# A change to a kernel

A Trainium2 kernel in raw Bass. Each change is traced through the code before it is run; then its result is given, and at the end why.

## The inputs

The reference program's inputs, by name, type and shape:

~~~text
x: float32 [16, 256, 2048]
ctx_4096: float32 [16, 256, 2048]
L0_ffn_W: float32 [2048, 2048]
L0_ffn_b: float32 [2048]
L0_ffn_A: float32 [64, 2048]
L0_ffn_B: float32 [2048, 64]
L0_ffn_gate_w: float32 [4, 2048]
L0_ffn_gate_b: float32 [4]
L1_xattn_conv_w: float32 [1, 2, 7]
L1_xattn_bn_gamma: float32 [1]
L1_xattn_bn_beta: float32 [1]
L1_ffn_router_weight: float32 [64, 2048]
L1_ffn_router_bias: float32 [64]
L1_ffn_expert_bias: float32 [64, 2048]
~~~

## The kernel

This version passes the check below. Parts that the changes do not touch are left out, as marked.

~~~python
import math
import numpy as np
import concourse.bass as bass
from concourse import mybir
from concourse.alu_op_type import AluOpType as ALU
from contextlib import ExitStack
FP32 = mybir.dt.float32
FP16 = mybir.dt.float16
BF16 = mybir.dt.bfloat16
UINT8 = mybir.dt.uint8
ACT = mybir.ActivationFunctionType
AX = mybir.AxisListType
# ... lines 13 to 40 left out
def counted(eng, n):
    return n if isinstance(n, int) else eng.snap(eng.to_reg(n))
def attention_phase(nc, x, ctx, xT, dft, x1, x1_squares, wT, w_rows, w_split, w_sums, w_cols, ctx_pairs, x_first, c_first, ident, vl, v_twice, last_squares, x_in2, c_in2, sums_out):
    NB, L, D = x.shape
    TT = L // P
    CW = 512
# ... lines 47 to 61 left out
    pb = lambda name, shape: stack.enter_context(nc.psum_tensor(name, shape, FP32))
# ... lines 63 to 66 left out
    with stack:
# ... lines 68 to 70 left out
        not_slot0 = sb("not_slot0", [P, 1])
# ... lines 72 to 78 left out
        kf = [sb(f"kf{i}", [P, 3, CW]) for i in range(2)]
        vf = [sb(f"vf{i}", [P, 3, CW]) for i in range(2)]
        pq, pe_, po_ = (sb(n, [P, 4, CW]) for n in ("prod_q", "prod_e", "prod_o"))
# ... lines 82 to 103 left out
        bx, by, bz, bu = (pb(n, [P, 2, 512]) for n in ("bx", "by", "bz", "bu"))
# ... lines 105 to 115 left out
        k_part, k_sb, v_sb, c_sb, wb_sb, fold_ok, e_sb = map(sem, (
            "k_part", "k_sb", "v_sb", "c_sb", "wb_sb", "w_folded", "e_sb"))
        p_mul, p_sum, top_a, top_cut, top_b, nmax_ok, w_cut, w_rec, ze_mul, ze_sum, zo_mul, zo_sum, odd_sb, apart_ok, joined_ok, x1_sum = map(sem, (
            "p_mul", "p_sum", "top_a", "top_cut", "top_b", "nmax_ok", "w_cut", "w_rec", "ze_mul", "ze_sum", "zo_mul", "zo_sum", "odd_sb", "apart_ok", "joined_ok", "x1_sum"))
# ... lines 120 to 144 left out
        def _(sp):
# ... lines 146 to 168 left out
            def step(it, k):
# ... lines 170 to 194 left out
                if h is not None:
                    kk = k - AFTER_I
                    s, c, bb = kk % 2, kk % CH, kk // CH
                    pair = counted(sp, it + bb // 2)
                    sp.wait_ge(x1_sum, CT * (h + 1))
                    sp.dma_start(x1[bass.ds(pair, 1), :, c * CT:(c + 1) * CT, bb % 2 * L:(bb % 2 + 1) * L].rearrange("a p j t -> p (a j) t"), xo[s][:]).then_inc(x1_out[s], 16)
# ... lines 201 to 218 left out
        def _(pool):
            pool.memset(not_slot0[:], 1.0).then_inc(const_set, 1)
            pool.memset(eps[:], EPS).then_inc(const_set, 1)
            pool.wait_ge(const_set, 2)
            pool.memset(not_slot0[0:1, :], 0.0).then_inc(const_set, 1)
            def add(out, products, added):
                v = products[:].rearrange("p (c w) n -> p c w n", w=2)
# ... lines 226 to 271 left out
            def spectrum_sum(it, k):
# ... lines 273 to 277 left out
                for a in range(2):
                    pool.wait_ge(p_mul, 2 * h + a + 1)
                    pool.tensor_tensor(pf[(k - AFTER_F) % 2][:, a, :], pq[:, 2 * a, :], pq[:, 2 * a + 1, :], ALU.add).then_inc(p_sum, 1)
# ... lines 281 to 323 left out
        def _(pe):
# ... lines 325 to 329 left out
            def step(it, k):
# ... lines 331 to 333 left out
                if f is not None:
# ... lines 335 to 338 left out
                    folded(bx, m_e, xe[kk % 2], q_mm)
# ... lines 340 to 342 left out
                    elif f == 1:
                        pe.wait_ge(k_sb, 1)
                    folded(by, m_e, ce[kk % 2], k_mm)
# ... lines 346 to 348 left out
                    elif f == 1:
# ... lines 350 to 362 left out
                if t is not None:
# ... lines 364 to 369 left out
                    for a in range(TT):
                        for j in range(CT):
                            mm = pe.transpose(by[:, a, j * P:(j + 1) * P], wk[s][:, j, a * P:(a + 1) * P], ident[:])
                    mm.then_inc(t_mm, 1)
                if f is not None:
                    s = (k - AFTER_F) % 2
                    pe.wait_ge(p_sum, 2 * f + 2)
                    pe.wait_ge(p_mul, 2 * (f + 1))
                    for j in range(CT):
                        for a in range(TT):
                            mm = pe.matmul(bx[:, j // 2, (j % 2) * L:(j % 2 + 1) * L], pf[s][:, a, j * P:(j + 1) * P], m_ic[:, a, :], start=a == 0, stop=a == TT - 1)
                        if j % 2:
                            mm.then_inc(c_mm, 1)
                if t is not None:
                    pe.wait_ge(fold_ok, 2 * (t + 1))
                    folded(by, m_e, we, we_mm)
# ... lines 386 to 392 left out
        def _(act):
            act.wait_ge(const_set, 3)
            def normalize(it, k):
# ... lines 396 to 401 left out
                for a in range(TT):
                    tile = xn[(kk // CH) % 2][:, a, c * CW:(c + 1) * CW]
                    act.activation(tile, tile, ACT.Identity, bias=nmr[:, a:a + 1], scale=rstd[:, a:a + 1]).then_inc(x_normed, 1)
            def split_step(it, k):
# ... lines 406 to 410 left out
                act.activation(w[:], w[:], ACT.Copy, scale=W_SCALE, accum_out=wcol[:, h:h + 1] if isinstance(h, int) else wcol[:, bass.ds(h, 1)]).then_inc(w_scaled, 1)
# ... lines 412 to 414 left out
                act.activation(wp[(k - 1) % 2][:, :, 0, :], w[:].rearrange("p (j n) -> p j n", n=P), ACT.Copy).then_inc(w_hi, 1)
            def last_rows(it, k):
# ... lines 417 to 425 left out
                act.activation(vl2[s][:], vl[s][:], ACT.Copy, scale=2.0).then_inc(vl2_ok, 1)
            def mean(it, k, a):
# ... lines 428 to 435 left out
                act.activation(xn[slot][:, a, :], xn[slot][:, a, :], ACT.Copy, accum_out=total[:, a:a + 1]).then_inc(ln_sum, 1)
                if a == TT - 1:
# ... lines 438 to 440 left out
                    act.activation(negative[:], total[:], ACT.Copy, scale=-1.0 / D).then_inc(ln_mean, 1)
# ... lines 442 to 454 left out
            def correlations(f, half):
# ... lines 456 to 458 left out
                act.activation(co[f % 2][:, 2 * half:2 * half + 2, :].rearrange("p j t -> p (j t)"), bx[:, half, :], ACT.Copy).then_inc(c_sb, 1)
            def step(it, k):
                f = chunk(it, k, AFTER_F)
                g = chunk(it, k, AFTER_I)
                t = chunk(it, k, AFTER_T)
                normalize(it, k)
                last_rows(it, k)
                split_step(it, k)
                mean(it, k, 1)
                squares(it, k, 1)
                if f is not None:
                    s = (k - AFTER_F) % 2
                    act.wait_ge(k_mm, f + 1)
                    if least(f, 2):
                        act.wait_ge(ze_mul, 2 * (f - 1))
                    act.activation(kf[s][:, 0, :], by[:, 0, :], ACT.Copy).then_inc(k_part, 1)
                    act.activation(kf[s][:, 2, :], by[:, 0, :], ACT.Copy, scale=-1.0).then_inc(k_part, 1)
                    act.activation(kf[s][:, 1, :], by[:, 1, :], ACT.Copy, scale=not_slot0[:]).then_inc(k_part, 1)
                    act.wait_ge(k_part, 3 * f + 3)
                    act.activation(kf[s][0:1, 2, :], by[0:1, 1, :], ACT.Copy).then_inc(k_sb, 1)
                if f is not None:
                    s = (k - AFTER_F) % 2
                    act.wait_ge(v_mm, f + 1)
                    if least(f, 2):
                        act.wait_ge(zo_mul, 2 * (f - 1))
                    act.activation(vf[s][:, 0:2, :], bz[:], ACT.Copy)
                    act.activation(vf[s][:, 2, :], bz[:, 0, :], ACT.Copy, scale=-1.0).then_inc(v_sb, 1)
                if t is not None:
                    s = (k - AFTER_T) % 2
                    act.wait_ge(top_b, CT * (t + 1))
                    act.activation(nmax[s][:], top[s][:, :, 0], ACT.Copy, scale=-1.0).then_inc(nmax_ok, 1)
# ... lines 490 to 496 left out
                if g is not None:
# ... lines 498 to 503 left out
                    act.activation(xo[s][:, :, 0:P - 1], bu[:].rearrange("p b (h t) -> p (b h) t", h=2)[:, :, 0:P - 1], ACT.Copy).then_inc(odd_sb, 1)
# ... lines 505 to 507 left out
                if h is not None:
                    w = wn[(k - 1) % 2]
                    act.wait_ge(wn_in[(k - 1) % 2], 16 * (h // 2 + 1))
                    act.activation(w[:], w[:], ACT.Copy, scale=W_SCALE, accum_out=wrow[:, h:h + 1]).then_inc(w_summed, 1)
                if t is not None:
# ... lines 513 to 515 left out
                    act.activation(wb[:], by[:, 1, :], ACT.Copy).then_inc(wb_sb, 1)
                b = batch(it, k - 3)
                if b is not None:
                    act.wait_ge(ln_mv, b + 1)
                    act.activation(std[:], var[:], ACT.Sqrt, bias=eps[:], scale=1.0 / D).then_inc(ln_std, 1)
# ... lines 521 to 530 left out
        def _(dve):
            dve.wait_ge(consts_in, 16 * N_CONST)
            def products(src, spectrum, out, mul):
                dve.tensor_tensor(out[:, 0:2, :], src, spectrum[:, 0:2, :], ALU.mult).then_inc(mul, 1)
                dve.tensor_tensor(out[:, 2:4, :], src, spectrum[:, 1:3, :], ALU.mult).then_inc(mul, 1)
# ... lines 536 to 559 left out
            def step(it, k):
# ... lines 561 to 563 left out
                if g is not None:
                    dve.wait_ge(wo_mm, g + 1)
                    if least(g, 1):
                        dve.wait_ge(zo_sum, g)
                    products(bz[:], vf[(k - AFTER_I) % 2], po_, zo_mul)
                scales(it, k)
                if t is not None:
                    s = (k - AFTER_T) % 2
                    cut_first(t, (2, 3))
                    for j in range(CT):
                        n_ready = counted(dve, CT * t + j + 1)
                        dve.wait_ge(consts_in, 16 * N_CONST)
                        dve.wait_ge(top_cut, n_ready)
                        dve.max(top[s][:, j, 8:16], wk[s][:, j, :]).then_inc(top_b, 1)
# ... lines 578 to 589 stand in the diff
                        dve.wait_ge(e_sb, CT * t + j - j % 2 + 2)
                        dve.scalar_tensor_tensor(wk[s][:, j, :], co[s][:, j, :], top[s][:, j, TOPK - 1:TOPK], bz[:, j // 2, (j % 2) * L:(j % 2 + 1) * L], ALU.is_ge, ALU.mult, accum_out=wsum[:, j:j + 1]).then_inc(w_cut, 1)
                    dve.wait_ge(w_cut, CT * (t + 1))
                    if least(t, 2):
                        dve.wait_ge(x1_sum, CT * (t - 1))
                    dve.reciprocal(wrec[s][:], wsum[:]).then_inc(w_rec, 1)
                variance(it, k)
                if g is not None:
                    kk = k - AFTER_I
                    s = kk % 2
# ... lines 600 to 614 left out
                if t is not None:
# ... lines 616 to 619 left out
                    dve.tensor_tensor(we[:, 0, :], by[:, 0, :], wb[:], ALU.add).then_inc(fold_ok, 1)
                    dve.tensor_tensor(we[:, 1, :], by[:, 0, :], wb[:], ALU.subtract).then_inc(fold_ok, 1)
# ... lines 622 to 631 left out
                if t is not None:
# ... lines 633 to 636 left out
                    products(by[:], kf[s], pe_, ze_mul)
# ... lines 638 to 640 left out
def ffn_phase(nc, x1, x1_squares, w_split, w_sums, w_cols, loraT, bias, gateT, gate_b, ctxT, ident_d, xn3, rows3, masks, feat, keep, bad, flag, gate_tiles, gate_in, conv_w, gamma, beta, x_first, c_first, x_in_first, c_in, sums_out):
    NPAIR, _, KT, T = x1.shape
    L = T // 2
    D = KT * P
    OT = KT
    R = loraT.shape[0]
    OG = w_split.shape[1]
# ... lines 648 to 657 left out
    GT, GU = 4, 8
# ... lines 659 to 679 left out
    with stack:
# ... lines 681 to 697 left out
        aug_a, aug_b = sb("aug_a", [P, OT * P], FP16), sb("aug_b", [P, OT * P], FP16)
        gh, gl = sb("gh", [P, KT, GC], FP16), sb("gl", [P, KT, GC], FP16)
        gmean = sb("gmean", [P, GC])
        wc = sb("w_cols_in", [P, KT // 2, OT // OG, 2])
        wcs, wsum = sb("w_sums_in", [P, OT, w_sums.shape[1] // OT]), sb("w_sums_col", [P, OT])
# ... lines 703 to 705 left out
        bcol = sb("bcol", [P, OT])
# ... lines 707 to 735 left out
        (k_in, spread_ok, wcs_ok, wsum_mm, cw_ok, gsum_mm, gmean_ok, gc_ok, g_hi, g_lo, bs_ok, bs_mm, bsum_ok, aug_hi, s_hi, aug_ok, id_ok, r_in, k_set, hi_ok, lo_ok, low2_ok, sq_ok, part_ok, sqsum_ok, fold_ok,
         g_mm, gsb_ok, t_mm, tok_ok, var2_ok, std2, rt_ok, rb_mm, r2_ok, sc_ok, low_ok, ready_ok, low_t, arhs_ok, w_used, out_mm, ev_ok, x2_ok,
         st3_mm, std3, r3t_ok, rb3_mm, r3_ok, xn3_ok, cmax_ok, smax_ok, csum_ok, xsum_ok,
         feat_ok, row_out, flag_mm, flag_ok, bn_ok, std_ok, guess_ok, off_ok, sign_ok, fin_ok, cut_ok, top_ok, kth_ok, mask_ok, bad_ok) = map(sem, (
             "k2_in", "w_sums_spread", "w_sums_ok", "w_sums_mm", "w_cols_ok", "gsum_mm", "gmean_ok", "g_centred", "g_hi", "g_lo", "lora_sum_ok", "lora_sum_mm", "lora_sums_ok", "aug_hi", "s_hi", "aug_ok", "ident16_ok", "red2_in", "k2_set", "x_hi", "x_lo", "x_lo2", "sq_ok", "part_ok", "sqsum_ok", "sq_fold",
             "g_mm", "gates_sb_ok", "tokens_mm", "token_ok", "var2_ok", "std2", "rstd2_ok", "r2_mm", "r2_ok", "sc_ok", "low_ok", "arhs_ready", "low_t", "arhs_ok", "w_used", "out_mm", "ev_ok", "x2_ok",
             "st3_mm", "std3", "rstd3_ok", "r3_mm", "r3_ok", "xn3_ok", "cmax_ok", "smax_ok", "csum_ok", "xsum_ok",
             "feat_ok", "row_out", "flag_mm", "flag_ok", "bn_ok", "std_ok", "guess_ok", "off_ok", "sign_ok", "fin_ok", "cut_ok", "top_ok", "kth_ok", "mask_ok", "bad_ok"))
        again = []
        block = stack.enter_context(nc.Block())
        SC_STEPS = 6
        N_IN = 128
        N_SET = 7 + WINDOW
        TOKENS = 15
        NORM3 = {2 + 2 * c: c for c in range(NCH)}
        FEAT = 4
        POOL_LOW = 2
# ... lines 753 to 767 stand in the diff
        is_last = lambda i: isinstance(i, int) and i == NPAIR - 1
        ended = lambda i: isinstance(i, int) and i == NPAIR
        def mask_steps(i, s, u, o):
            if first(i) and o in (1, 4):
                return (i, s, u, BEFORE + o + (o > 1)), (i, s, u, BEFORE + o + (o > 1) + 1)
            if first(i) and o < AHEAD:
                return (i, s, u, BEFORE + o + (o > 1) + (o > 4)),
            if o < KT - AHEAD:
                return (i, s, u, o + AHEAD),
            if not is_last(i) or o < KT - AHEAD + GT:
# ... lines 778 to 782 left out
        def _(sp):
            def load_w(o, c):
                n = (WQ * o + c) % WR
                sp.dma_start(ws[n][:].rearrange("p k a n -> p (k a n)"), w_split[o // OG, o % OG, :, c * CK:(c + 1) * CK, :, :].rearrange("p k a n -> p (k a n)")).then_inc(w_in[n], 16)
# ... lines 787 to 789 left out
            sp.dma_start(wc[:], w_cols.rearrange("p (i c j) -> p i c j", c=OT // OG, j=2)).then_inc(k_in, 16)
            sp.dma_start(wcs[:], w_sums.rearrange("p (o q) -> p o q", o=OT)).then_inc(k_in, 16)
            sp.dma_start(bcol[:], bias).then_inc(k_in, 16)
            sp.dma_start(ident[:], ident_d).then_inc(k_in, 16)
            for h in range(2):
                sp.dma_start(xr[1][h * R:(h + 1) * R, OT // OG:2 * OT // OG, :], loraT.rearrange("r (c n) -> r c n", n=T)).then_inc(k_in, 16)
# ... lines 796 to 799 left out
            def pair(i, s, u):
                for o in range(OT):
                    if o == 8 and not is_last(i):
                        sp.wait_ge(t_mm, i + 1)
                        if isinstance(i, int) and i == NPAIR - 2:
                            sp.wait_ge(sums_out[1], 16 * NPAIR)
                        sp.dma_start(red2[:], x1_squares[bass.ds(i + 1, 1), :, :].rearrange("a p t -> p (a t)")).then_inc(r_in, 16)
                    for c in range(WQ):
                        n = WQ * o + c
                        if n >= WR or not first(i):
                            sp.wait_ge(w_used, WQ * OT * i + n - WR + 1)
                            load_w(o, c)
# ... lines 812 to 819 left out
            pairs(sp, pair, tail)
        @block.gpsimd
        def _(pool):
# ... lines 823 to 864 left out
            def pair(i, s, u):
                for o in range(OT):
                    if o == 12 and not is_last(i):
                        low_part(i + 1, 1 - s)
                    norm3(i, 1 - s, o)
                    for im, _, _, om in mask_steps(i, s, u, o):
                        if (om >= GT or not first(im)) and om % GT >= 2:
                            load_next(im, om)
            pairs(pool, pair, lambda i, s, u: None)
        @block.tensor
        def _(pe):
            def setup():
# ... lines 877 to 882 left out
                pe.wait_ge(spread_ok, OT // OG)
                for c in range(OT // OG):
                    pe.matmul(w_rows[c][:], ones[:], xr[1][:, c, :], start=True, stop=True).then_inc(wsum_mm, 1)
                pe.wait_ge(bs_ok, 3)
                pe.matmul(ps_r[:, 0:R], ones[0:R, :], bsd[:], start=True, stop=True)
                pe.matmul(ps_r[:, R:R + 1], ones[:], bcs[:], start=True, stop=True).then_inc(bs_mm, 1)
            def main(i, o, between={}):
                b = o % RING
                def arrived(c):
                    n = WQ * o + c
                    pe.wait_ge(w_in[n % WR], 16 * (WQ * OT // WR) * i + 16 * (n // WR + 1))
                def product(k, a, x, start):
# ... lines 895 to 900 stand in the diff
                            arrived(k // CK)
                            pe.wait_ge(hi_ok, NCH * i + k // CK + 1)
                        product(k, 0, xh, k == 0)
                        product(k, 1, xh, False)
                    for k in range(KT):
                        c = k // CK
                        if k % CK == 0 and c >= POOL_LOW:
                            pe.wait_ge(low2_ok, (NCH - POOL_LOW) * i + c - POOL_LOW + 1)
                        elif k % CK == 0:
                            pe.wait_ge(lo_ok, POOL_LOW * i + c + 1)
# ... lines 911 to 914 left out
                    for k in range(KT):
                        if k in between:
                            between[k]()
                        if k % CK == 0:
                            arrived(k // CK)
                        for a, x in ((0, xh), (1, xh), (0, xl)):
                            mm = product(k, a, x, k == 0 and a == 0 and x is xh)
                        if k % CK == CK - 1:
                            mm.then_inc(w_used, 1)
            def correct(i, s, o):
# ... lines 925 to 930 stand in the diff
                pe.matmul(acc[o % RING][:], aug_b[:, o * P:(o + 1) * P], ar_b[:], start=False, stop=True).then_inc(out_mm, 1)
# ... lines 932 to 938 stand in the diff
                    for x, g in ((xh, gh), (xh, gl), (xl, gh)):
                        mm = pe.matmul(ps_g[0:GC, :], g[:, k, :], x[:, k, :], start=k == 0 and x is xh and g is gh, stop=k == KT - 1 and x is xl)
                mm.then_inc(g_mm, 1)
            def tokens(i):
                n_gates, n_used = counted(pe, i + 1), counted(pe, i)
                pe.wait_ge(r_in, 16 * (i + 1))
                pe.wait_ge(k_set, N_SET)
                pe.wait_ge(gsb_ok, n_gates)
                if first(i):
                    pe.wait_ge(gmean_ok, 1)
                else:
                    pe.wait_ge(k_set, N_SET)
                    pe.wait_ge(ready_ok, n_used)
                for q in range(QT):
                    pe.transpose(raw[:, q, :], gsb[:, q * P:(q + 1) * P], ident[0:GC, 0:GC])
                for q in range(QT):
                    mm = pe.matmul(sq2[:, q:q + 1], red2[:, q * P:(q + 1) * P], ones[:, 0:1], start=True, stop=True)
                mm.then_inc(t_mm, 1)
# ... lines 957 to 960 left out
            def corrections(i):
                pe.wait_ge(rt_ok, i + 1)
                if first(i):
                    pe.wait_ge(bsum_ok, 2)
                elif least(i, 2):
                    pe.wait_ge(r3_ok, i - 1)
                rows(rt, rb_mm)
                pe.wait_ge(ready_ok, i + 1)
                if first(i):
                    pe.wait_ge(id_ok, 1)
                for q in range(QT):
                    pe.matmul(ps_g[:, q * P:(q + 1) * P], ta[:, q, :, :].rearrange("p w r -> p (w r)"), ident16[:], start=True, stop=True)
                for q in range(QT):
                    mm = pe.matmul(ps_b[:, q * P:(q + 1) * P], tb[:, q, :], ident16[:], start=True, stop=True)
                mm.then_inc(low_t, 1)
# ... lines 976 to 994 left out
            def pair(i, s, u):
                for o in range(OT):
                    if o == LAG + 1:
                        main(i, o, {5 + 3 * first(i): lambda: corrections(i), 11 + 3 * first(i): lambda: correct(i, s, 0)})
                    elif o == LAG and first(i):
                        main(i, o, {8: lambda: tokens(i)})
                    else:
                        main(i, o)
                    if o == 0 and first(i):
                        setup()
                    if o == first(i):
                        gates(i)
                    if o == 1 and not first(i):
                        tokens(i)
                    for done in range(1 if o == LAG + 1 else o, o + 1 if o > LAG else 0):
                        correct(i, s, done)
                    if o == LAG + 1 and not first(i):
                        stats3(i)
                    if o == LAG + 2 and not first(i):
                        rows3_(i)
# ... lines 1015 to 1020 left out
            pairs(pe, pair, tail)
        @block.scalar
        def _(act):
            lora = xr[1][:, OT // OG:2 * OT // OG, :].rearrange("p c n -> p (c n)")
# ... lines 1025 to 1030 left out
            def high(i, s, n_in):
                for c in range(NCH):
                    k = slice(c * CK, (c + 1) * CK)
                    if not first(i):
                        act.wait_ge(w_used, WQ * OT * i - WQ + c + 1)
                    act.wait_ge(x_in[s][c], n_in)
                    act.activation(xh[:, k, :], xr[s][:, k, :], ACT.Copy).then_inc(hi_ok, 1)
            def gates(i):
# ... lines 1039 to 1041 left out
                act.activation(gsb[:], ps_g[0:GC, :], ACT.Copy, scale=1.0 / W_SCALE).then_inc(gsb_ok, 1)
            def deviation2(i):
                act.wait_ge(var2_ok, i + 1)
                if not first(i):
                    act.wait_ge(ready_ok, i)
                act.activation(std[:], v2[:], ACT.Sqrt, bias=eps[:]).then_inc(std2, 1)
            def corrections(i):
                act.wait_ge(rb_mm, i + 1)
                if not first(i):
                    act.wait_ge(x2_ok, OT * i)
                act.activation(r2[:], ps_r[:], ACT.Copy, scale=1.0 / W_SCALE).then_inc(r2_ok, 1)
                act.wait_ge(low_t, i + 1)
                if not first(i):
                    act.wait_ge(out_mm, OT * i)
                act.activation(ar_a[:], ps_g[:], ACT.Copy).then_inc(arhs_ok, 1)
                act.activation(ar_b[:], ps_b[:], ACT.Copy).then_inc(arhs_ok, 1)
            def deviation3(i):
# ... lines 1059 to 1062 left out
                act.activation(s3[:], ps_r[:, 0:QT], ACT.Sqrt, bias=eps[:], scale=1.0 / D).then_inc(std3, 1)
            def rows_(i):
# ... lines 1065 to 1067 left out
                act.activation(r3[:], ps_r[:], ACT.Copy).then_inc(r3_ok, 1)
            def sums(i, s, o):
                for n in range(4 * o, 4 * o + 4):
# ... lines 1071 to 1075 left out
                    act.activation(unread[:, 0, :], cf[n % 4][:], ACT.Copy, accum_out=fp[:, 1, n % 2, n // 2:n // 2 + 1]).then_inc(csum_ok, 1)
                    act.activation(unread[:, 1, :], xr[s][:, n // 2, (n % 2) * L:(n % 2 + 1) * L], ACT.Copy, accum_out=fp[:, 3, n % 2, n // 2:n // 2 + 1]).then_inc(xsum_ok, 1)
                if o == KT // 2 - 1:
                    act.wait_ge(xsum_ok, UNITS * i)
                    act.wait_ge(smax_ok, UNITS * i)
                    act.activation(feat[:, :, bass.ds(2 * (i - 1), 2), :], fp[:], ACT.Copy).then_inc(feat_ok, 1)
            def count(i, q, n):
# ... lines 1083 to 1092 left out
                if n == COUNTS - 1:
# ... lines 1094 to 1096 left out
                    act.activation(kth[q % 2][:], above[q % 2][:], ACT.Identity, bias=half[:], scale=-0.5).then_inc(fin_ok, 1)
# ... lines 1098 to 1109 left out
            def load_x1(i, s, u, c):
                if first(i):
                    act.wait_ge(wsum_mm, OT // OG)
                    act.wait_ge(aug_hi, 2)
                    act.wait_ge(aug_ok, OT // OG + 1)
# ... lines 1115 to 1128 left out
            def mask_slope(i, o):
# ... lines 1130 to 1133 left out
                act.activation(slope[o // GT % 2][:], st6[:, :, 2], ACT.Sqrt, scale=(0.5 / TOKENS_PER_STD) ** 2 / (SAMPLE // 2)).then_inc(std_ok, 1)
            def mask_first(i, o):
                if o % GT in (1, 2) and not ended(i):
                    count(i, o // GT, 2 * (o % GT) - 1)
            def mask_second(i, o):
                if o % GT < 3 and not ended(i):
                    count(i, o // GT, 2 * (o % GT))
            def step(i, s, u, o):
# ... lines 1142 to 1148 left out
                for im, _, _, om in masked[:1]:
                    mask_first(im, om)
                if not first(i) and FEAT <= o < FEAT + KT // 2:
                    sums(i, 1 - s, o - FEAT)
                for im, _, _, om in masked[:1]:
                    if om % GT == 0 and not ended(im):
                        mask_slope(im, om)
                if o == 14 and not is_last(i):
                    deviation2(i + 1)
                    act.wait_ge(x2_ok, OT * (i + 1))
                    square(square_at(i, NCH - 1), xr[s], NCH - 1)
                for im, _, _, om in masked[:1]:
                    mask_second(im, om)
# ... lines 1162 to 1166 left out
                if o in (4, 8, 12):
                    act.wait_ge(x2_ok, OT * i + o)
                    square(square_at(i, o // CK - 1), xr[s], o // CK - 1)
                if o == 15 and not is_last(i):
                    corrections(i + 1)
                for im, _, _, om in masked[1:]:
                    if om % GT == 0:
                        mask_slope(im, om)
                    mask_first(im, om)
                    mask_second(im, om)
            def pair(i, s, u):
                for o in range(OT):
                    step(i, s, u, o)
            def tail(i, s, u):
                act.wait_ge(part_ok, NCH * NPAIR - 1)
                for k in range(CK):
                    act.wait_ge(x2_ok, OT * NPAIR - CK + k + 1)
# ... lines 1184 to 1187 left out
                for o in range(KT // 2):
# ... lines 1189 to 1191 left out
                    elif o == 0:
# ... lines 1193 to 1195 left out
                    for c in range(NCH):
                        act.wait_ge(x_out[p][c], 16 * (NPAIR // 2))
                    act.wait_ge(m_out[p], 16 * (NPAIR // 2))
                act.wait_ge(row_out, 32 * NPAIR)
            high(0, 0, 16)
            act.wait_ge(k_set, N_SET)
            mask_slope(0, 0)
            mask_second(0, 0)
            act.wait_ge(k_in, N_IN)
            act.wait_ge(gc_ok, 2)
# ... lines 1206 to 1221 stand in the diff
            lora = xr[1][:, OT // OG:2 * OT // OG, :].rearrange("p c n -> p (c n)")
            def setup():
                dve.wait_ge(k_in, N_IN)
                dve.tensor_reduce(g32[:, :, WS].rearrange("p (i j) -> p i j", j=2), wc[:].rearrange("p i c j -> p i j c"), AX.X, ALU.add).then_inc(cw_ok, 1)
                dve.memset(g32[:, :, XS], 0.0).then_inc(id_ok, 1)
                dve.wait_ge(cw_ok, 1)
                dve.wait_ge(id_ok, 1)
                dve.tensor_scalar(g32[:, :, WS], g32[:, :, WS], 1.0 / W_SCALE, None, ALU.mult).then_inc(cw_ok, 1)
                dve.tensor_reduce(bs[:], lora[0:R, :], AX.X, ALU.add).then_inc(bs_ok, 1)
                dve.tensor_reduce(bcs[:], bcol[:], AX.X, ALU.add).then_inc(bs_ok, 1)
# ... lines 1232 to 1236 left out
                for c in range(OT // OG):
                    dve.tensor_tensor(xr[1][:, c, :].rearrange("p (j n) -> p j n", j=OG), ident[:].unsqueeze(1).broadcast_to([P, OG, P]), wsum[:, c * OG:(c + 1) * OG].unsqueeze(2).broadcast_to([P, OG, P]), ALU.mult).then_inc(spread_ok, 1)
            def setup_sums():
# ... lines 1240 to 1246 left out
                for c in range(OT // OG):
# ... lines 1248 to 1252 left out
                    dve.scalar_tensor_tensor(aug_b[SL:SL + 1, n], w_rows[c][SL:SL + 1, :], -1.0, aug_b[SL:SL + 1, n], ALU.mult, ALU.subtract).then_inc(aug_ok, 1)
# ... lines 1254 to 1260 left out
                dve.scalar_tensor_tensor(aug_a[R:P, :], lora[R:P, :], W_SCALE, aug_a[R:P, :], ALU.mult, ALU.subtract).then_inc(aug_ok, 1)
# ... lines 1262 to 1286 left out
            def variance2(i):
                n = TOKENS * i
                dve.wait_ge(t_mm, i + 1)
                if not first(i):
                    dve.wait_ge(tok_ok, n)
                else:
                    dve.wait_ge(bsum_ok, 2)
                dve.tensor_scalar(m2[:], raw[:, :, XS], 1.0 / D, None, ALU.mult).then_inc(tok_ok, 1)
                dve.tensor_scalar(m2b[:], raw[:, :, XS], 1.0 / D, bmean[:, 0:1], ALU.mult, ALU.add).then_inc(tok_ok, 1)
                dve.wait_ge(tok_ok, n + 1)
                dve.tensor_tensor(v2[:], m2[:], m2[:], ALU.mult).then_inc(tok_ok, 1)
                dve.wait_ge(tok_ok, n + 3)
                dve.scalar_tensor_tensor(v2[:], sq2, 1.0 / D, v2[:], ALU.mult, ALU.subtract).then_inc(var2_ok, 1)
            def tokens(i, s):
# ... lines 1301 to 1356 left out
            def first_guess(i, q):
                dve.wait_ge(std_ok, NGRP * i + q + 1)
                dve.scalar_tensor_tensor(guess[q % 2][:], slope[q % 2][:], -2.0 * z * TOKENS_PER_STD, st6[:, :, 1], ALU.mult, ALU.subtract).then_inc(guess_ok, 1)
# ... lines 1360 to 1434 left out
            def features(i, s, n):
                at = UNITS * (i - 1) + n
                n_used, n_now, n_next = counted(dve, at - 2), counted(dve, at + 1), counted(dve, at + 2)
                n_x2 = counted(dve, OT * i + (0 if ended(i) else FEAT + n // 4))
# ... lines 1439 to 1449 left out
                for b in range(2):
                    t = slice(b * L, (b + 1) * L)
                    dve.tensor_tensor_reduce(out=cf[(n + b) % 4][:], in0=mk[s][:, k, t], in1=xr[s][:, k, t], scale=1.0, scalar=NEG, op0=ALU.mult, op1=ALU.max,
                                             accum_out=fp[:, 0, b, k:k + 1]).then_inc(cmax_ok, 1)
                for b in range(2):
# ... lines 1455 to 1457 left out
                    dve.tensor_tensor_reduce(out=sf[b], in0=xr[s][:, k, t], in1=cf[(n + b) % 4][:], scale=1.0, scalar=NEG, op0=ALU.subtract, op1=ALU.max,
# ... lines 1459 to 1465 left out
            def take(i, s, o):
                at = OT * i + o
# ... lines 1468 to 1478 left out
            def mask_first(i, o):
                if o % GT in (1, 2) and not ended(i):
                    move_guess(i, o // GT, 2 * (o % GT) - 1)
            def mask_guess(i, o):
                if o % GT == 0 and not ended(i):
                    first_guess(i, o // GT)
            def mask_second(i, o):
                if o % GT < 2 and not ended(i):
                    move_guess(i, o // GT, 2 * (o % GT))
            def step(i, s, u, o):
# ... lines 1489 to 1491 left out
                for im, sm, um, om in masked[:1]:
                    mask_begin(im, om)
                if o <= 12 or is_last(i):
                    take(i, s, o)
                if o == 14 and not is_last(i):
                    variance2(i + 1)
                for im, sm, um, om in masked[:1]:
                    mask_first(im, om)
                if not is_last(i) and o == 12:
                    low_parts(i + 1, 1 - s)
                for im, sm, um, om in masked[:1]:
                    mask_guess(im, om)
                if o == 12 and not is_last(i):
                    for last in range(13, OT):
                        take(i, s, last)
                for im, sm, um, om in masked[:1]:
                    mask_step(im, sm, um, om)
                if o == 14 and not is_last(i):
                    tokens(i + 1, 1 - s)
                if is_last(i) and o == 12:
                    chunk_sums(i, 2)
                elif o in SUMS3 and not (is_last(i) and o > 12):
                    chunk_sums(i, SUMS3[o])
                for im, sm, um, om in masked[:1]:
                    mask_second(im, om)
                for im, sm, um, om in masked[1:]:
                    mask_begin(im, om)
                    mask_first(im, om)
                    mask_guess(im, om)
                    mask_step(im, sm, um, om)
                    mask_second(im, om)
            def pair(i, s, u):
                for o in range(OT):
                    step(i, s, u, o)
# ... lines 1526 to 1540 left out
                    if h + 2 < KT // 2:
                        last_scale(h + 2)
                    for n in range(4 * h, 4 * h + 4, 2):
                        features(i, 1 - s, n)
            first_low_parts()
            setup()
            moments(0, 0)
            first_guess(0, 0)
            mask_second(0, 0)
            setup_sums()
            for om in (1, 2):
# ... lines 1552 to 1562 stand in the diff
            pairs(dve, pair, tail)
    nc.clear_and_free_semaphores(sems)
    nc.all_engine_barrier()
    return again
def exact_masks_phase(nc, ctx_in_time, xn3, masks, feat, again, keep):
    NPAIR, _, KT, T = ctx_in_time.shape
    L = T // 2
    NEG = -3.0e38
    FULL, REST = keep // 8, keep % 8
    ROUNDS = FULL + (REST > 0)
    TAKES = 2 * (2 * ROUNDS + (REST > 0))
# ... lines 1574 to 1582 left out
    with stack:
# ... lines 1584 to 1596 left out
        def _(sp):
            sp.wait_ge(set_ok, 1)
            with sp.If(again[0] > 0):
                with sp.Fori(0, NPAIR) as i, sp.Fori(0, KT) as n:
# ... lines 1601 to 1611 left out
        def _(dve):
            dve.wait_ge(set_ok, 1)
            with dve.If(again[1] > 0):
                with dve.Fori(0, NPAIR) as i, dve.Fori(0, KT) as n:
# ... lines 1616 to 1662 left out
def gates_and_experts_phase(nc, feat, gate_tiles, gate_in, shift_d, keep, xn3, rows3, masks, att, routerT, router_b, expert_b, tail_rows, out):
    NPAIR, _, KT, T = xn3.shape
# ... lines 1665 to 1680 left out
    pb = lambda name, shape: stack.enter_context(nc.psum_tensor(name, shape, FP32))
    sem = lambda name: stack.enter_context(nc.semaphore(name))
    with stack:
# ... lines 1684 to 1724 left out
        x_in = [[sem(f"x3_in{i}_{c}") for c in range(NCH)] for i in range(2)]
        mk_in, s3_in, m3_in = ([sem(f"{n}{i}") for i in range(2)] for n in ("mk3_in", "s3_in", "m3_in"))
        stored = [sem(f"out_stored{i}") for i in range(NCH)]
        (k_in, k_set, rsum_mm, rsum_ok, g_ok, dev_mm, u_ok, x3_ok, sq_ok, half_ok, sq0_mm, lg_mm, lg_ok, tr_mm, step_ok, var_ok, std_ok, arg_ok, exp_ok, wd_ok,
         wt_mm, wds_ok, ab_mm, a1_ok, prod_ok, bias_mm, out_ok) = map(sem, (
             "k3_in", "k3_set", "rsum_mm", "rsum_ok", "g3_ok", "dev3_mm", "u3_ok", "x3_ok", "sq3_ok", "sq3_half", "sq0_mm", "lg_mm", "lg_ok", "tr_mm", "step_ok", "var4_ok", "std4_ok", "arg_ok", "exp_ok", "wd_ok",
             "wt3_mm", "wds_ok", "ab_mm", "a1_ok", "prod_ok", "bias_mm", "out_ok"))
        (shift_in, fy_ok, y_mm, y_ok, halo_mm, halo_ok, tap_ok, sum_ok, mu_mm, mu_ok, cen_ok, zsq_ok, zvar_mm, zstd_ok,
         rs_ok, sc_ok, bn_ok, sig_ok, back_mm, a2_ok, att_ok) = map(sem, (
             "shift_in", "fy_ok", "y_mm", "y_ok", "halo_mm", "halo_ok", "tap_ok", "z_sum_ok", "mu_mm", "mu_ok", "cen_ok", "zsq_ok", "zvar_mm", "zstd_ok",
# ... lines 1735 to 1749 stand in the diff
        @block.sync
        def _(sp):
            def load_masks(i, s):
                sp.dma_start(mk[s][:], masks[bass.ds(i, 1), :, :, :].rearrange("a p k t -> p (a k) t")).then_inc(mk_in[s], 16)
                sp.dma_start(s3[s][:], rows3[1:2, bass.ds(i, 1), :].rearrange("r a t -> r (a t)")).then_inc(s3_in[s], 16)
            sp.dma_start(shift, shift_d).then_inc(shift_in, 16)
            sp.dma_start(rt[:, :, 0:E], routerT.rearrange("(k p) e -> p k e", p=P)).then_inc(k_in, 16)
            sp.dma_start(rb[:], router_b.partition_broadcast(P)).then_inc(k_in, 16)
            sp.dma_start(eb[0:E, :], expert_b).then_inc(k_in, 16)
            sp.dma_start(eb[E:B, :], tail_rows[:, 0:D]).then_inc(k_in, 16)
# ... lines 1760 to 1767 left out
            def pair(i, s, u):
                load_means(i, s)
                if not is_last(i):
                    if least(i, 1):
                        n_gates = counted(sp, NH * i)
                        sp.wait_ge(k_in, 80)
                        sp.wait_ge(u_ok, n_gates)
                    load_masks(i + 1, 1 - s)
                for c in range(NCH):
                    if not is_last(i):
                        if least(i, 1):
                            n_used = counted(sp, NH * (i - 1) + CH * (c + 1))
                            sp.wait_ge(k_in, 80)
                            sp.wait_ge(prod_ok, n_used)
                        load_x(i + 1, 1 - s, c)
                    if least(i, 1):
                        n_out = counted(sp, KT * (i - 1) + CK * (c + 1))
                        sp.wait_ge(k_in, 80)
                        sp.wait_ge(out_ok, n_out)
                        store(i - 1, c)
# ... lines 1788 to 1796 left out
            pairs(sp, pair, tail)
        @block.gpsimd
        def _(pool):
# ... lines 1800 to 1817 left out
            def pair(i, s, u):
                for h in range(NH):
                    if h in (2, 5):
                        halve(i, 2 + h // 4)
                    if least(i, 1):
                        product(i, 1 - s, h)
                if not is_last(i):
                    halve(i + 1, 0)
                    halve(i + 1, 1)
# ... lines 1827 to 1831 left out
            pairs(pool, pair, tail)
        @block.tensor
        def _(pe):
# ... lines 1835 to 1865 left out
            def bias(i, s, u, k):
                if k >= RING:
                    pe.wait_ge(out_ok, KT * (i - 1) + k - RING + 1)
                elif least(i, 2):
# ... lines 1870 to 1880 left out
            def squares(i, c):
# ... lines 1882 to 1886 left out
                elif c == 0:
# ... lines 1888 to 1895 left out
            def pair(i, s, u):
                earlier = least(i, 1)
                def biases(*tiles):
                    if earlier:
                        for k in tiles:
                            bias(i, 1 - s, u + s - 1, k)
                biases(0, 1, 2)
                squares(i, 1)
                logits(i, s, 2)
                biases(3, 4, 5)
                logits(i, s, 3)
                if not is_last(i):
                    deviation(i + 1, 1 - s, u + s)
                squares(i, 2)
                biases(6, 7, 8)
                squares(i, 3)
                biases(9, 10, 11, 12, 13, 14, 15)
                pe.wait_ge(lg_ok, i + 1)
                if earlier:
                    pe.wait_ge(a1_ok, i)
                else:
                    pe.wait_ge(rsum_ok, 1)
                for q in range(QT):
                    mm = pe.transpose(raw[:, q, :], lgs[:, q * P:(q + 1) * P], ident[0:A, 0:A])
                mm.then_inc(tr_mm, 1)
                if not is_last(i):
                    logits(i + 1, 1 - s, 0)
                    logits(i + 1, 1 - s, 1)
                    squares(i + 1, 0)
                weights(i, s)
# ... lines 1926 to 1931 left out
            pairs(pe, pair, tail)
        @block.scalar
        def _(act):
            act.wait_ge(k_set, 7)
            act.wait_ge(y_mm, 1)
            act.activation(y[:, :, PAD:PAD + W], yt, ACT.Copy).then_inc(y_ok, 1)
            act.wait_ge(rsum_mm, 1)
            act.activation(rsum[:], rw_ps[:, 0:E], ACT.Copy).then_inc(rsum_ok, 1)
# ... lines 1940 to 1945 left out
            act.activation(rs[:], tot[:, 2:4], ACT.Sqrt, bias=eps[:], scale=1.0 / N).then_inc(zstd_ok, 1)
            act.wait_ge(bn_ok, 4)
            act.activation(z, z, ACT.Sigmoid).then_inc(sig_ok, 1)
            def gates(i, s, c):
                if least(i, 1):
                    act.wait_ge(u_ok, NH * (i - 1) + CH * (c + 1))
                for k in range(c * CK, (c + 1) * CK):
                    for bb in range(2):
                        b = 2 * i + bb
                        t = slice(bb * L, (bb + 1) * L)
                        g = act.activation(gc[c][:, k - c * CK, t], mk[s][:, k, t], ACT.Identity, bias=att[:, 1, k % 2, bass.ds(b, 1), k // 2], scale=att[:, 0, k % 2, bass.ds(b, 1), k // 2])
                g.then_inc(g_ok, 1)
            def squares(i, s, c):
# ... lines 1959 to 1961 left out
                elif least(i, 1):
                    act.wait_ge(lg_mm, i)
                act.activation(sq[c % (NCH - 1)][:], xr[s][:, c * CK:(c + 1) * CK, :], ACT.Square).then_inc(sq_ok, 1)
            def pair(i, s, u):
                follows = not is_last(i)
                squares(i, s, 2)
                if follows:
                    act.wait_ge(mk_in[1 - s], 16 * (u + s + 1))
                    gates(i + 1, 1 - s, 0)
                squares(i, s, 3)
                if follows:
                    gates(i + 1, 1 - s, 1)
                act.wait_ge(lg_mm, i + 1)
                if least(i, 1):
                    act.wait_ge(tr_mm, i)
                act.activation(lgs[:], lw[0:A, :], ACT.Copy).then_inc(lg_ok, 1)
                if follows:
                    gates(i + 1, 1 - s, 2)
                    squares(i + 1, 1 - s, 0)
                    gates(i + 1, 1 - s, 3)
                act.wait_ge(var_ok, i + 1)
                act.activation(r4[:], r4[:], ACT.Sqrt, bias=eps[:]).then_inc(std_ok, 1)
                act.wait_ge(arg_ok, i + 1)
                act.activation(sc[:], lt[:], ACT.Exp).then_inc(exp_ok, 1)
                if follows:
                    squares(i + 1, 1 - s, 1)
                act.wait_ge(wt_mm, i + 1)
                if least(i, 2):
                    act.wait_ge(bias_mm, KT * (i - 1))
                act.activation(wds[s][0:A, :], rw_ps[0:A, :], ACT.Copy).then_inc(wds_ok, 1)
                act.wait_ge(ab_mm, i + 1)
                if least(i, 2):
                    act.wait_ge(prod_ok, NH * (i - 1))
                act.activation(a1[s][:], rw_ps[:], ACT.Identity, bias=ones[:, 0:1]).then_inc(a1_ok, 1)
# ... lines 1996 to 2001 left out
            pairs(act, pair, lambda: None)
        @block.vector
        def _(dve):
# ... lines 2005 to 2122 left out
            def pair(i, s, u):
                def outputs(*tiles):
                    if least(i, 1):
                        for k in tiles:
                            output(i, 1 - s, k)
                def ahead(h):
                    if not is_last(i):
                        x3(i + 1, 1 - s, u + s, h)
                x3(i, s, u, 4)
                x3(i, s, u, 5)
                x3(i, s, u, 6)
                outputs(0, 1, 2)
                x3(i, s, u, 7)
                outputs(3, 4, 5, 6)
                ahead(0)
                outputs(7, 8, 9)
                ahead(1)
                outputs(10, 11, 12, 13, 14, 15)
                routing(i, s, u)
# ... lines 2142 to 2146 left out
            pairs(dve, pair, tail)
def autocorrelation_lora_ffn_channel_attention_experts(nc, t):
# ... lines 2149 to 2162 left out
    sem = lambda name: stack.enter_context(nc.semaphore(name))
# ... lines 2164 to 2219 left out
~~~

## The check

Each version is built for the chip and then run in the instruction-level simulator with its race detector on. The run must end, and the outputs must be finite and agree with the reference within bounds. A version can fail by a data race, a semaphore race, a deadlock, NaN or inf, wrong values, a read of memory that it has not written, or a refusal by the build. The simulator fills memory that was never written with NaN and refuses most reads of bytes that still belong to an earlier tile. The race detector takes semaphore waits and drains, with what follows from them, as order. Queue order serves between TensorE's matmuls and transposes, except in the row-tile case below; on another engine it does not order a compute instruction's write after an earlier compute instruction's read, whatever the distance. It also counts as data races, when nothing orders them, two engines on one PSUM bank and 32-partition quadrant, reads included; two matmuls from different row tiles of one tiling mode into one bank and quadrant; and two Pool instructions in which different Q7 cores both read or both write the same 16 partitions, the cores being counted from each operand's start partition. A wait on an engine's compute instruction covers its earlier compute instructions. Most reads of SBUF or PSUM bytes last written under another tensor's name are refused, padding included.

## Change 1, to the kernel above

~~~diff
--- before.py
+++ after.py
@@ -578,12 +578,15 @@
                 if f is not None:
                     s = (k - AFTER_F) % 2
                     dve.wait_ge(q_mm, f + 1)
-                    dve.wait_ge(k_sb, f + 1)
+                    dve.wait_ge(k_part, 3 * f + 2)
                     dve.scalar_tensor_tensor(kf[s][0:1, 0, :], vl2[s][0:1, :], L / 2.0, by[0:1, 0, :], ALU.mult, ALU.add).then_inc(dc_ok, 1)
                     if least(f, 1):
                         dve.wait_ge(p_sum, 2 * f)
                     dve.wait_ge(dc_ok, f + 1)
-                    products(bx[:], kf[s], pq, p_mul)
+                    dve.wait_ge(k_part, 3 * f + 3)
+                    dve.tensor_tensor(pq[:, 0:2, :], bx[:], kf[s][:, 0:2, :], ALU.mult).then_inc(p_mul, 1)
+                    dve.wait_ge(k_sb, f + 1)
+                    dve.tensor_tensor(pq[:, 2:4, :], bx[:], kf[s][:, 1:3, :], ALU.mult).then_inc(p_mul, 1)
                 if t is not None:
                     s = (k - AFTER_T) % 2
                     for j in range(CT):
@@ -753,15 +756,8 @@
         SUMS3 = {7: 0, 9: 1, 13: 2, 15: 3}
         AHEAD, BEFORE = 2 * GT, GT + 2
         def pairs(eng, pair, tail):
-            pair(0, 0, 0)
-            pair(1, 1, 0)
-            if NPAIR > 4:
-                with eng.Fori(1, NPAIR // 2 - 1) as it:
-                    pair(2 * it, 0, it)
-                    pair(2 * it + 1, 1, it)
-            if NPAIR > 2:
-                pair(NPAIR - 2, 0, NPAIR // 2 - 1)
-                pair(NPAIR - 1, 1, NPAIR // 2 - 1)
+            for i in range(NPAIR):
+                pair(i, i % 2, i // 2)
             tail(NPAIR, 0, NPAIR // 2)
         least = lambda i, n: not isinstance(i, int) or i >= n
         first = lambda i: not least(i, 1)
@@ -895,6 +891,8 @@
                     return pe.matmul(acc[b][:], ws[(WQ * o + k // CK) % WR][:, k % CK, a, :], x[:, k, :], start=start, stop=False)
                 if o >= RING or not first(i):
                     pe.wait_ge(x2_ok, OT * i + o - RING + 1)
+                elif o == 2:
+                    pe.wait_ge(aug_ok, OT // OG)
                 if o == 0:
                     for k in range(KT):
                         if k % CK == 0:
@@ -925,6 +923,7 @@
                 if o == 0:
                     if first(i):
                         pe.wait_ge(s_hi, 2 * (OT // OG))
+                        pe.wait_ge(aug_ok, OT // OG + 1)
                         pe.wait_ge(aug_hi, 2)
                     pe.wait_ge(arhs_ok, 2 * (i + 1))
                 pe.matmul(acc[o % RING][:], aug_a[:, o * P:(o + 1) * P], ar_a[:], start=False, stop=False)
@@ -932,7 +931,7 @@
             def gates(i):
                 if first(i):
                     pe.wait_ge(g_lo, 1)
-                    pe.wait_ge(aug_ok, OT // OG + 1)
+                    pe.wait_ge(aug_ok, 1)
                 else:
                     pe.wait_ge(arhs_ok, 2 * i)
                 for k in range(KT):
@@ -1206,16 +1205,17 @@
             act.activation(gh[:], g32, ACT.Copy, scale=W_SCALE).then_inc(g_hi, 1)
             act.activation(aug_a[:], lora, ACT.Copy, scale=W_SCALE).then_inc(aug_hi, 1)
             act.activation(aug_b[0:R, :], lora[0:R, :], ACT.Copy, scale=W_SCALE).then_inc(aug_hi, 1)
-            for om in (1, 2):
-                mask_first(0, om)
-                mask_second(0, om)
+            mask_first(0, 1)
+            mask_second(0, 1)
             gates(0)
+            mask_first(0, 2)
+            mask_second(0, 2)
+            deviation2(0)
             mask_slope(0, GT)
             mask_second(0, GT)
-            deviation2(0)
+            corrections(0)
             mask_first(0, GT + 1)
             mask_second(0, GT + 1)
-            corrections(0)
             pairs(act, pair, tail)
         @block.vector
         def _(dve):
@@ -1552,11 +1552,11 @@
                 mask_first(0, om)
                 mask_second(0, om)
             moments(0, 1)
+            variance2(0)
+            first_guess(0, 1)
+            tokens(0, 0)
+            mask_second(0, GT)
             mask_step(0, 0, 0, GT)
-            first_guess(0, 1)
-            mask_second(0, GT)
-            variance2(0)
-            tokens(0, 0)
             mask_first(0, GT + 1)
             mask_step(0, 0, 0, GT + 1)
             mask_second(0, GT + 1)
@@ -1735,15 +1735,8 @@
              "zrs_ok", "zsc_ok", "zbn_ok", "sig_ok", "back_mm", "a2_ok", "att_ok"))
         block = stack.enter_context(nc.Block())
         def pairs(eng, pair, tail):
-            pair(0, 0, 0)
-            pair(1, 1, 0)
-            if NPAIR > 4:
-                with eng.Fori(1, NPAIR // 2 - 1) as it:
-                    pair(2 * it, 0, it)
-                    pair(2 * it + 1, 1, it)
-            if NPAIR > 2:
-                pair(NPAIR - 2, 0, NPAIR // 2 - 1)
-                pair(NPAIR - 1, 1, NPAIR // 2 - 1)
+            for i in range(NPAIR):
+                pair(i, i % 2, i // 2)
             tail()
         is_last = lambda i: isinstance(i, int) and i == NPAIR - 1
         least = lambda i, n: not isinstance(i, int) or i >= n
~~~

### Trace

1. Hunks in order.
- Attention DVE: the `k_sb` wait before the row-0 fix becomes `k_part >= 3f+2`. `products(bx, kf, pq)` is split, with waits on `k_part >= 3f+3` and `k_sb >= f+1`. Touches `kf`, `by`, `bx`, `pq`.
- FFN `pairs`: the `Fori` becomes a Python loop.
- PE `main`: at o == 2 of pair 0, a wait `aug_ok >= OT // OG`.
- PE `correct`: at o == 0 of pair 0, a wait `aug_ok >= OT // OG + 1`.
- PE `gates`: the `aug_ok` wait falls to 1.
- ACT preamble: `gates(0)`, `deviation2(0)` and `corrections(0)` move earlier among the mask counts.
- DVE preamble: `variance2(0)`, `tokens(0, 0)`, `first_guess(0, 1)` and `mask_second(0, GT)` move before `mask_step(0, 0, 0, GT)`.
- Last phase `pairs`: unrolled.

2. Row-0 fix at f = 0. ACT issues `kf[:,0]` from `by[:,0]` (k_part 1), `kf[:,2]` from `by[:,0]` (2), `kf[:,1]` from `by[:,1]` (3), then `kf[0:1,2]` from `by[0:1,1]` (k_sb 1). DVE at k_part >= 2 reads `by[0:1,0,:]` and writes `kf[s][0:1,0,:]`. Can both engines meet in one bank? `by` is [P,2,512] fp32, so each half is 2 KiB, one bank. Both ACT reads of half 0 are complete at 2, and the remaining reads are in half 1. The write to `kf` row 0 follows the first ACT write, and nothing later on ACT writes `kf[:,0]`. `vl2` was written by `last_rows`, earlier on ACT than the awaited increment. For f = 5 the threshold is 17, of which 15 come from earlier chunks, and all come from ACT alone. Closed.

3. Split products. The first reads `kf[:,0:2]`: part 0 is covered by `dc_ok >= f+1`, part 1 by `k_part >= 3f+3`. ACT may still write `kf[0:1,2,:]`, which is disjoint. The second reads parts 1 and 2 after `k_sb >= f+1`. `p_mul` still rises by two per chunk, and `pq` reuse follows `p_sum >= 2f`. Pool takes `pq[:,0]` and `pq[:,1]` at 2h+1, which the first product wrote. Each product reads only `bx` from PSUM, so the one-PSUM-input limit in the Trainium skill's PSUM page holds.

4. Was `dc_ok` an indirect proof of `k_sb` for some writer of `by`? The folded product at the next chunk has `elif f == 1: pe.wait_ge(k_sb, 1)`, and the PE's earlier `p_mul >= 2(f+1)` implies the second product, hence `k_sb`. The transposes into `by` in a step read `wk[s]`, whose final writer is the `w_cut` instruction. DVE issues that after the f-products of the same step, behind the `k_sb` wait. The transposes' exact waits are left out, but any wait that covers `w_cut` covers `k_sb`. For kf reuse, ACT waits `ze_mul >= 2(f-1)`, and those products come later on DVE than the split ones. Closed as far as printed.

5. FFN unrolling. With NPAIR = 8 the old calls gave (0,0,0), (1,1,0), (2,0,1), (3,1,1), up to (6,0,3), (7,1,3). The new loop gives the same triples from i % 2 and i // 2. `least`, `is_last` and `ended` accept integers, and for middle i, `least(i, 2)` is true both ways. `counted` returns an int unchanged. `bass.ds(i + 1, 1)` already took integers in the peeled pairs. Each wait has the value its register form held. Closed.

6. PE `aug_ok`. OT // OG is 4 if OT is 16 and OG 4. DVE increments once per c after reading `w_rows[c]`, then once more for `aug_a[R:P]`, total 5. PE order in pair 0 is main 0, setup, main 1, gates, main 2. Which banks `w_rows` occupies is left out. `gates` writes `ps_g`, now with only `w_rows[0]` proved read. Every later bank write comes after main 2's wait for all four. The layout consistent with a count of 1 has `ps_g` as `w_rows[0]`, but this cannot be confirmed from printed lines. Main 1 uses `acc[1]` with no `aug_ok` wait before or after the change.

7. Do operands of `gates` need the stronger wait? They are `gh`, `gl`, `xh`, `xl`: `g_lo >= 1` covers the weights, and main 0 waited `hi_ok`, `lo_ok` and `low2_ok`. `aug_a` and `aug_b` are read in `correct`, where the new wait of 5 stands with `s_hi` and `aug_hi`. `tokens(0)` and `corrections(0)` on PE do not read `aug_a`. Closed.

8. Deadlock through ACT `gates(0)`. It follows counts 1 and 2 of group 0. Those need guesses from DVE `mask_second(0,0)` and move 1, and DVE reaches move 1 after `setup_sums`. `g_mm` needs main 0, setup, main 1 and `g_lo`. The producer line of `g_lo` is left out. The old PE gate waited aug_ok 5 from `setup_sums`, and the new need is no larger. DVE move 3 waits for ACT count 3, now behind `g_mm`, but PE needs no move 3. Closed.

9. Deadlock around `deviation2(0)`. DVE: moves 1 to 3, `moments(0,1)`, `variance2(0)` waiting `t_mm >= 1`. PE `tokens(0)` in main LAG needs `gsb_ok`, which ACT has given. ACT counts 3 and 4 need moves 2 and 3, both earlier on DVE. Then var2_ok 1 releases `deviation2`, `mask_slope(0,GT)` gives std_ok 2, and DVE `first_guess(0,1)` waits exactly NGRP*0 + 2. DVE `tokens` needs only `std2` among printed ACT results, already given. No cycle.

10. `corrections(0)` on ACT now precedes count 1 of group 1. It needs `rb_mm` and `low_t`. PE gets there after `rt_ok` and `ready_ok`, which the passing order already produced before ACT's `corrections(0)`: DVE ran `tokens` before move 1. DVE between `tokens` and move 1 waits for count 0 of group 1, which ACT issues before `corrections(0)`. `mask_step(0,0,0,4)` concerns group 0, whose `kth` ACT finished in `mask_second(0,2)`. No cycle is visible.

11. Does `mask_second(0,GT)` before `mask_step` open a race? ACT count 1 of group 1 may now overlap `mask_step`. The printed buffers alternate by q % 2: `guess`, `slope`, `kth`, `above`. Group 1 uses slot 1, group 0's threshold slot 0. The order of `guess_ok` increments, first guess then moves, is kept. The bodies of `count` and `mask_step` are left out, so a shared scratch cannot be excluded, though none is printed.

12. `slope[1]` and `st6`: `moments(0,1)` still precedes both readers, and `variance2` writes `m2`, `m2b`, `v2` only. `std` in `deviation2` is separate from `slope`. Closed.

13. Last phase. The triples match as in step 5. `tail()` keeps its form. ACT's `16 * (u + s + 1)` for i = 3 is 16 * 3, the third load into slot 0 (pairs 0, 2, 4). Slices `bass.ds(b, 1)` stay one column wide. Closed.

14. Weighing. No certain fault was found. The riskiest new access is the PE write of `ps_g` in `gates(0)` while DVE still reads `w_rows[1..3]`. Main 2's `aug_ok >= OT // OG` guards the `acc` banks, but `ps_g` itself rests on an unprinted layout. Second is the DVE read of `by[0:1,0,:]`, closed by `k_part >= 3f+2` and separate banks. The forecast is a pass, with a data race as the main alternative.

Verdict before the run: it passes the check (chance of passing: 80 in 100).

### Result

The version passed the check. It also gave the right result on a Trainium2 chip.

## Why change 1 passed

A near version failed with a data race:

~~~text
PsumBankConflict: PSUM bank conflict (core 0): DVE READ(by) and the earlier Activation READ(by) both use PSUM bank 2, partitions 0-31, and nothing orders them: the earlier instruction is Activation instruction #37 and engine DVE is only synchronized with Activation instructions through #35.
Prior Instruction I-6659 : ACT Activation out=[dt.float32@kf0_set+1024:[[1536, 128], [1, 512]]] in=[dt.float32@by_set:[[1024, 128], [1, 512]], 0, -1, 0] func=ActivationFunctionType.Copy  update:S[k_part]++1
[cut]
~~~

From that version to this one:

~~~diff
--- before.py
+++ after.py
@@ -473,6 +473,6 @@
                         act.wait_ge(ze_mul, 2 * (f - 1))
                     act.activation(kf[s][:, 0, :], by[:, 0, :], ACT.Copy).then_inc(k_part, 1)
+                    act.activation(kf[s][:, 2, :], by[:, 0, :], ACT.Copy, scale=-1.0).then_inc(k_part, 1)
                     act.activation(kf[s][:, 1, :], by[:, 1, :], ACT.Copy, scale=not_slot0[:]).then_inc(k_part, 1)
-                    act.activation(kf[s][:, 2, :], by[:, 0, :], ACT.Copy, scale=-1.0).then_inc(k_part, 1)
                     act.wait_ge(k_part, 3 * f + 3)
                     act.activation(kf[s][0:1, 2, :], by[0:1, 1, :], ACT.Copy).then_inc(k_sb, 1)
@@ -579,10 +579,10 @@
                     s = (k - AFTER_F) % 2
                     dve.wait_ge(q_mm, f + 1)
-                    dve.wait_ge(k_part, 3 * f + 1)
+                    dve.wait_ge(k_part, 3 * f + 2)
                     dve.scalar_tensor_tensor(kf[s][0:1, 0, :], vl2[s][0:1, :], L / 2.0, by[0:1, 0, :], ALU.mult, ALU.add).then_inc(dc_ok, 1)
                     if least(f, 1):
                         dve.wait_ge(p_sum, 2 * f)
                     dve.wait_ge(dc_ok, f + 1)
-                    dve.wait_ge(k_part, 3 * f + 2)
+                    dve.wait_ge(k_part, 3 * f + 3)
                     dve.tensor_tensor(pq[:, 0:2, :], bx[:], kf[s][:, 0:2, :], ALU.mult).then_inc(p_mul, 1)
                     dve.wait_ge(k_sb, f + 1)
~~~

The easiest place to break is the DVE row-0 fix, which reads `by[0:1, 0, :]` while ACT is still draining `by`. The deciding rule, stated by both the check and the Trainium skill's PSUM page, is that two engines may not be on one bank and 32-partition quadrant unordered, reads included.

In the near version ACT wrote parts 0, 1 and 2 in that order, and DVE waited only for `3 * f + 1`. The message shows the result. The prior instruction I-6659 writes `kf0_set+1024`, which is part 2, and reads `by_set` at offset 0, the first half. It is Activation #37, while DVE was ordered only through #35, the part 0 copy.

The passing version issues the part 2 copy second and waits for `3 * f + 2`, so both ACT reads of half 0 are complete. The later ACT reads use `by[:, 1, :]`. Each half is 512 fp32, exactly 2 KiB, hence another bank. Since part 1 is now third, the first product waits for `3 * f + 3`, and the second waits for `k_sb`, which covers the row-0 write into part 2. In the kernel before the change, `dve.wait_ge(k_sb, f + 1)` ahead of the fix protected all of this.

The new order with the old threshold of `3 * f + 1` was not run.

The trace in hindsight. The forecast was right. Step 2 decided it: it counted both ACT reads of half 0 as complete at `k_part >= 3f+2` and placed the rest in the other bank, the exact point on which the near version failed. Step 3 closed the split products. 

Step 6 rested on the unprinted bank layout of `w_rows` and `ps_g`, with 16 and 4 assumed for OT and OG. Steps 4, 8, 10 and 11 leaned partly on left-out waits or bodies (transposes, `g_lo`, `count`, `mask_step`). The simulator pass settles those doubts as the check sees them. The chip run shows only that the result was right there.

To carry over. When a wait on a copy sequence's last increment is weakened to an earlier one, count which instructions still read the same PSUM bank and quadrant, reads included, and recount every later threshold if the copies are reordered.
